# A change to a kernel

A Trainium2 kernel in raw Bass. Each change is traced through the code before it is run; then its result is given, and at the end why.

## The inputs

From the reference program:

~~~python
kernel_name = 'mk_flamingo_gated_d2_seqx_r8_0a5cc0'
~~~

The reference program's inputs, by name, type and shape:

~~~text
x: float32 [16, 64, 512]
ctx_4096: float32 [16, 64, 512]
mask_BxSxS2_ff0: float32 [16, 64, 64]
g_xattn: float32 [2]
g_ffn: float32 [2]
L0_xattn_wq: float32 [512, 4096]
L0_xattn_wk: float32 [512, 1024]
L0_xattn_wv: float32 [512, 1024]
L0_xattn_wo: float32 [4096, 512]
L0_ffn_Wg: float32 [1376, 512]
L0_ffn_Wu: float32 [1376, 512]
L0_ffn_Wd: float32 [512, 1376]
L1_xattn_Wq: float32 [64, 64]
L1_xattn_bq: float32 [64]
L1_xattn_Wk: float32 [64, 64]
L1_xattn_bk: float32 [64]
L1_xattn_Wv: float32 [64, 64]
L1_xattn_bv: float32 [64]
L1_ffn_W_base: float32 [512, 512]
L1_ffn_b_base: float32 [512]
L1_ffn_lora_A: float32 [16, 8, 512]
L1_ffn_lora_B: float32 [16, 512, 8]
L1_ffn_router_W: float32 [16, 512]
L1_ffn_router_b: float32 [16]
L1_ffn_domain_prior: float32 [16]
L1_ffn_active: int32 [4]
~~~

## The kernel

This version passes the check below. Parts that the changes do not touch are left out, as marked.

~~~python
from contextlib import ExitStack
import numpy as np
import concourse.bass as bass
from concourse import mybir
ALU = mybir.AluOpType
ACT = mybir.ActivationFunctionType
F32 = mybir.dt.float32
F32R = mybir.dt.float32r
BF16 = mybir.dt.bfloat16
I32 = mybir.dt.int32
AX_X = mybir.AxisListType.X
P = 128
B, S, D = 16, 64, 512
NT = B * S // P
DC = D // P
HQ, HKV, DH = 32, 8, 128
# ... lines 17 to 21 left out
FT = -(-F // P)
FL = F - (FT - 1) * P
FGROUPS = [(0, 512), (512, 512), (1024, F - 1024)]
NFG = len(FGROUPS)
AREA = 2 * DC * B * S + 6 * DC * DH + 2 * DC * B * S
assert 2 * FT * D <= AREA - 2 * DC * B * S
def f32(ap):
    return ap.bitcast(F32)
# ... lines 30 to 37 left out
class Ctx:
    def __init__(self, nc, stack):
        self.nc, self.stack = nc, stack
    def sb(self, name, shape, dt=F32, stack=None):
        return (stack or self.stack).enter_context(self.nc.sbuf_tensor(name, shape, dt))
    def ps(self, name, shape, dt=F32, stack=None):
        return (stack or self.stack).enter_context(self.nc.psum_tensor(name, shape, dt))
    def sem(self, name):
        return self.stack.enter_context(self.nc.semaphore(name))
# ... lines 47 to 50 left out
def attention_block(cx, K, x_dram, ctx_dram, mask_dram, wq_dram, wk_dram, wv_dram, wo_dram, trig_dram,
                    ffn_dram):
    nc = cx.nc
    with ExitStack() as st:
        def sb(name, shape, dt=F32):
            return cx.sb(name, shape, dt, st)
# ... lines 57 to 91 left out
        sem = cx.sem
# ... lines 93 to 120 left out
        s_av = sem("s_av")
# ... lines 122 to 204 left out
        def _(pe):
# ... lines 206 to 219 left out
            def item(G, pos, part):
# ... lines 221 to 232 left out
                if kind in "kv":
                    hf, w = ITEMS[pos][1], int(kind == "v")
                    wh, wl, ah, al = wkv_hi[w], wkv_lo[w], ctxT_hi, ctxT_lo
                    cols = slice(0, DH)
                else:
# ... lines 238 to 240 left out
                    cols = slice(h * DH, (h + 1) * DH)
# ... lines 242 to 302 left out
            def slot(g, last, jp, u, U, items):
# ... lines 304 to 318 left out
                for tl in range(2):
                    for par in range(2):
                        rows = slice(par * S, (par + 1) * S)
                        mm = pe.matmul(av[par][:, tl * P:(tl + 1) * P], v_nat[rows, 2 * u + tl, :],
                                       probT[rows, tl, :], start=True, stop=True)
                mm.then_inc(s_av, 1)
# ... lines 325 to 333 left out
        def _(act):
            def wq_piece(par, nth, c):
                if c == 0:
                    act.wait_ge(s_wq_in[par], 16 * (nth + 1))
                act.copy(wq_hi[par][:, c, :], wq_raw[:, par, c, :]).then_inc(s_wq_hi, 1)
            def wo_piece(par, nth, c):
                if c == 0:
                    act.wait_ge(s_wo_in[par], 16 * (nth + 1))
                h, cols = c // 2, slice((c % 2) * 256, (c % 2 + 1) * 256)
                act.copy(wo_hi[par][:, h, cols], wo_raw[:, par, h, cols]).then_inc(s_wo_hi, 1)
            def wkv_piece(G, which):
                act.wait_ge(s_wkv_in, 32 * (G + 1))
                act.copy(wkv_hi[which][:, :, :], wkv_raw[which][:, :, :]).then_inc(s_wkv_hi, 1)
# ... lines 347 to 352 left out
            def evacuate(G, pos):
                bankp, stream = proj[pos % 2], NI * G + pos
                if ITEMS[pos][0] == "v":
                    act.wait_ge(s_proj, stream + 1)
                    act.copy(vT[:, :], bankp[:, :]).then_inc(s_proj_read, 1)
                else:
# ... lines 359 to 364 left out
                    act.copy(rope_swap[64:128, rp, :], bankp[0:64, :]).then_inc(s_proj_read, 1)
# ... lines 366 to 399 left out
            def body(g, last):
                for jp, u, U, items in slots(g, last):
# ... lines 402 to 410 left out
                    act.wait_ge(s_av, U + 1)
# ... lines 412 to 429 left out
        def _(dve):
            def lo_tile(n):
# ... lines 432 to 434 left out
                dve.tensor_tensor(out=lo[:, :, t * P:(t + 1) * P],
                                  in0=bank[4 + n % 4][:, :].rearrange("p (c t) -> p c t", c=DC),
                                  in1=f32(hi[:, :, t * P:(t + 1) * P]), op=ALU.subtract).then_inc(s_tr_lo, 1)
# ... lines 438 to 449 left out
            def normalise_tiles(tiles):
                for t in tiles:
                    if t >= 2:
                        dve.wait_ge(s_tr, NT + t - 1)
                    dve.tensor_scalar(xn[t % 2][:, :], K.x[:, t, :], meanvar[:, t, 0:1], rstd[:, t:t + 1],
                                      ALU.subtract, ALU.mult).then_inc(s_xn, 1)
# ... lines 456 to 459 left out
            def times_cos(G, pos):
# ... lines 461 to 464 left out
                dve.tensor_tensor(out=rope_cos[:, rp, :].rearrange("p (b s) -> p b s", s=S),
                                  in0=proj[pos % 2][:, :].rearrange("p (b s) -> p b s", s=S),
                                  in1=cos_b, op=ALU.mult).then_inc(s_cos, 1)
            def soft_first(U, u):
# ... lines 469 to 477 left out
                dve.tensor_tensor(out=pr, in0=pr, in1=row_max[:, u % 2, :].unsqueeze(2).to_broadcast([P, 4, S]),
                                  op=ALU.subtract).then_inc(s_soft, 1)
# ... lines 480 to 485 left out
            def accumulate(T, t, last_pair):
                dve.wait_ge(s_wo, T + 1)
                if last_pair:
                    dve.wait_ge(K.s_res, 2 * t + 2)
                    dve.scalar_tensor_tensor(out=K.x[:, t, :], in0=wo_ps[t % 2][:, :], scalar=K.gate[:, 0:1],
                                             in1=K.x[:, t, :], op0=ALU.mult, op1=ALU.add).then_inc(s_acc, 1)
# ... lines 492 to 507 left out
            dve.sem_inc(s_acc, 2)
# ... lines 509 to 512 left out
            def slot(g, last, jp, u, U, items):
# ... lines 514 to 520 left out
                for par in range(2):
                    dve.tensor_tensor(out=oT_lo[:, :, :, par, :],
                                      in0=av[par][:, 0:2 * P].rearrange("p (t h q) -> p t h q", t=2, h=2),
                                      in1=f32(oT_hi[:, :, :, par, :]), op=ALU.subtract).then_inc(s_oT_lo, 1)
# ... lines 525 to 537 left out
        def _(pool):
            def lo_piece(hi, lo, raw, s_hi, s_lo, value):
                pool.wait_ge(s_hi, value)
                pool.tensor_tensor(out=lo, in0=raw, in1=f32(hi), op=ALU.subtract).then_inc(s_lo, 1)
# ... lines 542 to 544 left out
            def wo_piece(par, j, c):
                h, cols = c // 2, slice((c % 2) * 256, (c % 2 + 1) * 256)
# ... lines 547 to 565 left out
            def rotate(G, pos):
# ... lines 567 to 569 left out
                pool.tensor_tensor(out=sw, in0=sw, in1=sin_b, op=ALU.mult).then_inc(s_rope, 1)
# ... lines 571 to 578 left out
            def add_gated(t):
                pool.wait_ge(s_acc, 2 + 2 * (4 * NPAIR - 2 * UNITS) + t + 1)
                pool.tensor_tensor(out=K.acc[:, t, :], in0=K.acc[:, t, :], in1=K.gate[:, 0:1].to_broadcast([P, D]),
                                   op=ALU.mult).then_inc(K.s_res, 1)
# ... lines 583 to 585 left out
            def normalise(U, u):
                pr = prob[u % 2][:, :, :, :].rearrange("p t b k -> p (t b) k")
                pool.wait_ge(s_soft, 5 * U + 5)
                pool.tensor_tensor(out=pr, in0=pr, in1=row_inv[:, u % 2, :].unsqueeze(2).to_broadcast([P, 4, S]),
                                   op=ALU.mult).then_inc(s_prob, 1)
# ... lines 591 to 622 left out
def ffn_weights(cx, K, W, load_next):
    nc = cx.nc
    with ExitStack() as tmp:
        def sb(name, shape, dt=F32):
            return cx.sb(name, shape, dt, tmp)
# ... lines 628 to 643 left out
        D_PIECES = [(r, lo, n) for r in range(DC) for lo, n in FGROUPS]
        NTILE = 2 * FT
        assert FT // 2 - 1 == DC
        def tiles(eng, step, per_pair=None):
            for w in range(2):
# ... lines 649 to 653 left out
                for r in range(FT - 3, FT):
                    b, rows = (w + r) % 2, P if r < FT - 1 else FL
# ... lines 656 to 659 left out
        with nc.Block() as block:
# ... lines 661 to 679 left out
            def _(dve):
                def scales(w, amax, scale, inv):
                    dve.tensor_scalar(scale, amax, 1.0 / W_QMAX, SCALE_MIN, ALU.mult, ALU.max).then_inc(s_scale, 1)
# ... lines 683 to 689 left out
                for s in (s_quant, s_T_dve):
                    dve.sem_inc(s, 2)
# ... lines 692 to 742 left out
            def _(act):
# ... lines 744 to 750 left out
                def shift_d(m):
                    r, lo, cols = D_PIECES[m]
                    shift(NTILE + m, m % 2, raw_d[:, r, lo:lo + cols], inv_d[:, r:r + 1], P, cols)
                act.sem_inc(s_shift, 2)
                act.sem_inc(s_S_sb, 2)
                act.sem_inc(s_T_act, 2)
                act.wait_ge(s_scale, 2)
                shift_w(0, 0, 0, P)
                def step(w, r, b, rows, nxt):
# ... lines 760 to 766 left out
                    act.copy(W.row[w][:, bass.ds(r * P, rows)], bankS[b][:, 0:rows]).then_inc(s_S_sb, 1)
                    if b == 1:
                        act.copy(W.T[w][:, :, bass.ds(r * P, rows)], bankT[b][:, 0:DC, 0:rows]).then_inc(s_T_act, 2)
                tiles(act, step)
                for m, (r, lo, cols) in enumerate(D_PIECES):
                    if m + 1 < len(D_PIECES):
                        shift_d(m + 1)
                    if m % NFG == 0:
                        act.wait_ge(s_T, NTILE + m + 3)
                        act.copy(W.row_d[:, r * P:(r + 1) * P], bankS[r % 2][:, 0:P]).then_inc(s_S_sb, 1)
            @block.tensor
            def _(pe):
                pe.wait_ge(K.s_ident, 3)
                pe.sem_inc(s_T, 2)
# ... lines 781 to 810 left out
def ffn_block(cx, K, W):
    nc = cx.nc
    with ExitStack() as st:
        def sb(name, shape, dt=F32):
            return cx.sb(name, shape, dt, st)
        def sb2(name, shape, dt=F32):
            return [sb(f"{name}{i}", shape, dt) for i in range(2)]
# ... lines 818 to 836 left out
        sem = cx.sem
# ... lines 838 to 866 left out
        with nc.Block() as block:
            @block.vector
            def _(dve):
                def front_scale(t, i):
                    v = NF * t
                    dve.tensor_scalar(xn[i][:, :], row(K.x, t), meanvar[:, bass.ds(t, 1), 0], rstd[:, bass.ds(t, 1)],
                                      ALU.subtract, ALU.mult).then_inc(s_front, 1)
# ... lines 874 to 890 left out
                def output(t, i):
                    dve.wait_ge(s_down, t + 1)
                    dve.wait_ge(s_add, t + 1)
                    dve.scalar_tensor_tensor(out=y[i][:, :], in0=down_ps[:, :], scalar=h_gate[i][:, :],
                                             in1=W.row_d[:, :], op0=ALU.mult, op1=ALU.mult).then_inc(s_out, 1)
# ... lines 896 to 907 left out
                dve.sem_inc(s_out, 1)
# ... lines 909 to 924 left out
            def _(pool):
                def make_h(t, i, n):
# ... lines 927 to 929 left out
                    pool.tensor_tensor(out=h[i][:, lo:lo + w], in0=gate[b][:, 0:w], in1=up[b][:, 0:w],
                                       op=ALU.mult).then_inc(s_h, 1)
                pool.sem_inc(s_add, 2)
# ... lines 933 to 947 left out
            def _(act):
# ... lines 949 to 952 left out
                def xT_copy(t, i):
                    act.wait_ge(s_xT, t + 1)
                    act.copy(xqT[i][:, :, :], xT_ps[:, 0:DC, :]).then_inc(s_xT_sb, 1)
# ... lines 956 to 959 left out
                def hT_copy(t, i):
# ... lines 961 to 963 left out
                    act.copy(hqT[i][0:FL, FT - 1, :], hT_ps[1][0:FL, FT - 9, :]).then_inc(s_hT_sb, 1)
# ... lines 965 to 968 left out
                def h_int(t, i):
                    act.wait_ge(s_h_shift, t + 1)
                    act.activation(hq[i][:, :], h_shift[:, :], ACT.Copy, bias=-MAGIC).then_inc(s_hq, 1)
                def x_int(t, i):
                    act.wait_ge(s_x_shift, t + 1)
                    act.activation(xq[i][:, :], x_shift[i][:, :], ACT.Copy, bias=-MAGIC).then_inc(s_xq, 1)
                act.sem_inc(s_hT_sb, 1)
# ... lines 976 to 1045 left out
                run_tiles(pe, body)
                h_transpose(NT - 1, 1)
                down(NT - 1, 1)
# ... lines 1049 to 1054 stand in the diff
class Raw1:
    pass
def block1_raw(cx, st):
    R = Raw1()
    def sb(name, shape, dt=F32):
        return cx.sb(name, shape, dt, st)
    R.qkv = [sb(f"l1_raw{i}", [S, S]) for i in range(3)]
    R.base = sb("l1_raw_base", [P, DC, D])
    R.a = sb("l1_raw_a", [P, D])
    R.b = sb("l1_raw_b", [P, DC, P])
    R.r = sb("l1_raw_r", [E_ALL, D])
    R.rb, R.prior = sb("l1_raw_rb", [E_ALL, 1]), sb("l1_raw_prior", [E_ALL, 1])
    R.act_i = sb("l1_act_i", [P, E_ACT], I32)
    R.s_in = cx.sem("s_l1_in")
    R.n_loads = 6 + 6 + E_ALL + 3 + 1
    return R
def load_block1(sp, W, R, a):
    def load(dst, src):
        sp.dma_start(dst, src).then_inc(R.s_in, 16)
# ... lines 1074 to 1079 left out
    for h in range(2):
        rows = slice(h * S, (h + 1) * S)
# ... lines 1082 to 1086 left out
    for i, name in enumerate(("L1_xattn_Wq", "L1_xattn_Wk", "L1_xattn_Wv")):
        load(R.qkv[i][:, :], a[name])
    load(R.act_i[:, :], a["L1_ffn_active"].partition_broadcast(P))
def block1_weights(cx, K, W, R, ctx_dram):
    nc = cx.nc
    with ExitStack() as tmp:
        def sb(name, shape, dt=F32):
            return cx.sb(name, shape, dt, tmp)
        spread = [sb(f"l1_spread{i}", [E_ALL, P]) for i in range(2)]
        act_f = sb("l1_act_f", [P, E_ACT])
        act_neg = sb("l1_act_neg", [P, E_ACT])
# ... lines 1098 to 1104 stand in the diff
        stats, var_eps = sb("l1_stats", [P, NT, 6]), sb("l1_var_eps", [P, NT])
        s_stat = cx.sem("s_l1_stat")
        ps = [cx.ps(f"l1w_ps{i}", [P, 512], F32, tmp) for i in range(8)]
        s_zero, s_in, n_loads = cx.sem("s_l1_zero"), R.s_in, R.n_loads
        s_iota, s_sel = cx.sem("s_l1_iota"), cx.sem("s_l1_sel")
        s_mm, s_ev, s_lo, s_ln = cx.sem("s_l1_mm"), cx.sem("s_l1_ev"), cx.sem("s_l1_lo"), cx.sem("s_l1_ln")
        with nc.Block() as block:
            @block.gpsimd
            def _(pool):
                for i in range(3):
                    pool.memset(W.qkv[i][:, :], 0.0).then_inc(s_zero, 1)
                pool.iota(rank_i[:, :], pattern=[[1, RANK]], base=0, channel_multiplier=0).then_inc(s_iota, 1)
# ... lines 1117 to 1125 left out
            def _(dve):
                dve.wait_ge(s_in, 16 * n_loads)
                dve.wait_ge(s_iota, 2)
                dve.tensor_copy(act_f[:, :], R.act_i[:, :]).then_inc(s_sel, 1)
                dve.tensor_copy(rank_f[:, :], rank_i[:, :]).then_inc(s_sel, 1)
                dve.tensor_copy(part_f[:, :], part_i[:, :]).then_inc(s_sel, 1)
                dve.wait_ge(s_sel, 3)
                dve.tensor_scalar(act_neg[:, :], act_f[:, :], 0.0, float(E_ALL), ALU.is_lt, ALU.mult
                                  ).then_inc(s_sel, 1)
                dve.wait_ge(s_sel, 4)
                dve.tensor_tensor(out=act_neg[:, :], in0=act_f[:, :], in1=act_neg[:, :], op=ALU.add
                                  ).then_inc(s_sel, 1)
                dve.wait_ge(s_sel, 5)
                dve.tensor_scalar(act_f[:, :], act_neg[:, :], 0.0, float(E_ALL - 1), ALU.max, ALU.min
                                  ).then_inc(s_sel, 1)
                dve.wait_ge(s_sel, 6)
                dve.tensor_scalar(sel_e[:, :], act_f[0:E_ALL, :], part_f[0:E_ALL, :], None, ALU.is_equal
                                  ).then_inc(s_sel, 1)
                dve.scalar_tensor_tensor(out=want[:, :, :], in0=act_f[:, :].unsqueeze(2).to_broadcast([P, E_ACT, RANK]),
# ... lines 1145 to 1152 stand in the diff
                dve.wait_ge(K.s_gate, 1)
                dve.tensor_scalar(W.base_row[:, :], W.base_row[:, :], K.gate[:, 3:4], None, ALU.mult
                                  ).then_inc(s_sel, 1)
# ... lines 1156 to 1163 left out
                for c in range(DC):
                    dve.wait_ge(s_ev, c + 1)
                    dve.tensor_tensor(out=W.base_lo[:, c, :], in0=ps[c][:, :], in1=f32(W.base_hi[:, c, :]),
                                      op=ALU.subtract).then_inc(s_lo, 1)
                dve.wait_ge(s_ev, DC + 1)
                dve.tensor_tensor(out=W.low_lo[:, :, :], in0=ps[4][:, 0:DC * NLOW].rearrange("p (c n) -> p c n", c=DC),
                                  in1=f32(W.low_hi[:, :, :]), op=ALU.subtract).then_inc(s_lo, 1)
# ... lines 1171 to 1176 stand in the diff
                pe.wait_ge(K.s_ident, 3)
                for c in range(DC):
                    for o in range(DC):
                        mm = pe.transpose(ps[c][:, o * P:(o + 1) * P], R.base[:, o, c * P:(c + 1) * P], K.ident[:, :])
# ... lines 1181 to 1187 stand in the diff
                for i in range(2):
                    mm = pe.matmul(ps[5][:, i * E_ACT:(i + 1) * E_ACT], spread[i][:, :], sel_e[:, :], start=True, stop=True)
                mm.then_inc(s_mm, 1)
                for c in range(DC):
                    mm = pe.transpose(ps[6][:, c * P:(c + 1) * P], R.b[:, c, :], K.ident[:, :])
                mm.then_inc(s_mm, 1)
                for i in range(3):
# ... lines 1195 to 1201 stand in the diff
                    act.wait_ge(s_mm, c + 1)
                    act.copy(W.base_hi[:, c, :], ps[c][:, :]).then_inc(s_ev, 1)
                act.wait_ge(s_mm, DC + 1)
                act.copy(W.low_hi[:, :, :], ps[4][:, 0:DC * NLOW].rearrange("p (c n) -> p c n", c=DC)).then_inc(s_ev, 1)
                act.wait_ge(s_mm, DC + 3)
                act.copy(bT[:, :], ps[6][:, :]).then_inc(s_ev, 1)
                act.wait_ge(s_mm, DC + 4)
                act.wait_ge(s_zero, 3)
                for i in range(3):
                    for h in range(2):
                        rows = slice(h * S, (h + 1) * S)
# ... lines 1213 to 1219 stand in the diff
        def sb(name, shape, dt=F32):
            return cx.sb(name, shape, dt, st)
        def sb2(name, shape, dt=F32):
            return [sb(f"{name}{i}", shape, dt) for i in range(2)]
        stats, meanvar = sb("b_stats", [P, NT, 6]), sb("b_meanvar", [P, NT, 2])
        var_eps, rstd = sb("b_var_eps", [P, NT]), sb("b_rstd", [P, NT])
# ... lines 1226 to 1232 stand in the diff
        e = [area.take(f"b_e{i}", [P, D]) for i in range(4)]
        eT = [area.take(f"b_eT{i}", [P, DC, D]) for i in range(2)]
        x3 = sb2("b_x3", [P, D])
        x3n = sb("b_x3n", [P, D])
        x3T_hi, x3T_lo = sb("b_x3T_hi", [P, DC, P], F32R), sb("b_x3T_lo", [P, DC, P], F32R)
        x3_stats, x3_mv, x3_ve, x3_rstd = sb("b_x3_stats", [P, 6]), sb("b_x3_mv", [P, 2]), sb("b_x3_ve", [P, 1]), sb("b_x3_rstd", [P, 1])
# ... lines 1239 to 1246 stand in the diff
        av_ps = cx.ps("av_ps", [P, D], F32, st)
        qkv_ps = cx.ps("qkv_ps", [P, D], F32, st)
        y_ps = cx.ps("y_ps", [P, D], F32, st)
        misc_ps = cx.ps("misc_ps", [P, D], F32, st)
        sem = cx.sem
        s_stat, s_rstd = sem("s_b_stat"), sem("s_b_rstd")
# ... lines 1253 to 1262 left out
        s_eT_sb = sem("s_b_eT_sb")
        s_av = sem("s_b_av")
        s_x3 = sem("s_b_x3")
        s_x3_rstd = sem("s_b_x3_rstd")
        s_x3T = sem("s_b_x3T")
        s_x3T_hi, s_x3T_lo = sem("s_b_x3T_hi"), sem("s_b_x3T_lo")
# ... lines 1269 to 1275 stand in the diff
        s_store = [sem(f"s_b_store{i}") for i in range(2)]
        def run_tiles(eng, body):
# ... lines 1278 to 1282 left out
        def qk_bank(t, which):
            return y_ps if which == 1 and isinstance(t, int) and t == 0 else qkv_ps
        def row(tensor, t):
            return tensor[:, bass.ds(t, 1), :].rearrange("p a d -> p (a d)")
        with nc.Block() as block:
            @block.tensor
            def _(pe):
                def q_or_k(t, i, which):
                    if which == 0:
                        pe.wait_ge(K.s_ctx_again, 16)
                    if not (isinstance(t, int) and t == 0):
                        pe.wait_ge(s_qkv_sb, 3 * t + which)
                    pe.matmul(qk_bank(t, which)[:, :], W.qkv[which][:, :], row(K.acc, t), start=True, stop=True
                              ).then_inc(s_qkv, 1)
                def v_item(t, i):
                    pe.wait_ge(s_qkv_sb, 3 * t + 2)
                    pe.wait_ge(s_xn, t + 1)
                    for c in range(DC):
                        mm = pe.matmul(qkv_ps[:, c * P:(c + 1) * P], xn[i][:, c * P:(c + 1) * P], W.qkv[2][:, :],
# ... lines 1302 to 1315 stand in the diff
                    pe.wait_ge(s_w, m + 1)
                    if not (isinstance(m, int) and m < 2):
                        pe.wait_ge(s_eT_sb, m - 1)
# ... lines 1319 to 1334 stand in the diff
                    pe.wait_ge(s_zT_sb, t + 1)
                    for c in range(DC):
                        mm = pe.transpose(misc_ps[:, c * P:(c + 1) * P], x3n[:, c * P:(c + 1) * P], K.ident[:, :])
                    mm.then_inc(s_x3T, 1)
                def base(t, i):
                    pe.wait_ge(s_x3T_lo, t + 1)
                    pe.wait_ge(s_res, t + 1)
                    for c in range(DC):
                        mm = mm3(pe, misc_ps[:, 0:NZ + E_ACT], x3T_hi[:, c, :], x3T_lo[:, c, :], W.low_hi[:, c, :],
                                 W.low_lo[:, c, :], c == 0, c == DC - 1)
                    mm.then_inc(s_y, 1)
                def base_part(chunks):
                    for c in chunks:
                        mm3(pe, y_ps[:, :], x3T_hi[:, c, :], x3T_lo[:, c, :], W.base_hi[:, c, :], W.base_lo[:, c, :],
# ... lines 1349 to 1355 stand in the diff
                    pe.matmul(y_ps[:, :], zT[:, :], W.low_b[:, :], start=False, stop=True).then_inc(s_lora, 1)
                def early(t, i):
# ... lines 1358 to 1360 left out
                def body(t, i, first, last):
                    for n in range(NB):
                        logits(t, i, n)
                        if not first and n == 7:
                            z_T(t - 1)
                        if n >= 2:
# ... lines 1367 to 1376 stand in the diff
                            if n == 2:
                                q_or_k(t + 1, 1 - i, 0)
                            if n == 4:
                                q_or_k(t + 1, 1 - i, 1)
                        if not first:
# ... lines 1382 to 1388 left out
                                base_part([2, 3])
                                lora(t - 1)
# ... lines 1391 to 1400 stand in the diff
                z_T(t)
                lora(t)
            @block.vector
            def _(dve):
# ... lines 1405 to 1413 left out
                def normalise(t, i):
                    dve.tensor_scalar(xn[i][:, :], row(K.x, t), meanvar[:, bass.ds(t, 1), 0], rstd[:, bass.ds(t, 1)],
                                      ALU.subtract, ALU.mult).then_inc(s_xn, 1)
                def lo_q(t, i):
                    dve.wait_ge(s_qk_hi, 2 * t + 1)
                    for par in range(2):
                        own, other = slice(par * S, (par + 1) * S), slice((1 - par) * S, (2 - par) * S)
                        op = dve.scalar_tensor_tensor(out=q_stack[i][par][other, :], in0=qkv_ps[own, :],
                                                      scalar=W.bias[own, 0:1], in1=f32(q_stack[i][par][own, :]),
                                                      op0=ALU.add, op1=ALU.subtract)
                    op.then_inc(s_qkv_sb, 1)
                def lo_k(t, i):
# ... lines 1426 to 1432 stand in the diff
                    dve.wait_ge(s_qkv, 3 * t + 3)
                    dve.tensor_tensor(out=v[i][:, :, :], in0=qkv_ps[:, :].rearrange("p (c n) -> p c n", c=DC),
                                      in1=W.bv_row[:, :].unsqueeze(1).to_broadcast([P, DC, P]), op=ALU.add
                                      ).then_inc(s_qkv_sb, 1)
                def row_max(t, n):
                    dve.wait_ge(s_r, NB * t + n + 1)
                    dve.tensor_reduce(out=neg_max[:, n:n + 1], in_=r_ps[n % 2][:, :], op=ALU.max, axis=AX_X, negate=True
                                      ).then_inc(s_max, 1)
                def reciprocal(t, n):
                    dve.wait_ge(s_e, NB * t + n + 1)
# ... lines 1443 to 1449 stand in the diff
                    dve.bn_stats(x3_stats[:, :], x3[i][:, :]).then_inc(s_x3, 1)
                    dve.wait_ge(s_x3, w + 2)
# ... lines 1452 to 1455 left out
                def x3_normalise(t, i):
                    dve.wait_ge(s_x3_rstd, t + 1)
                    dve.tensor_scalar(x3n[:, :], x3[i][:, :], x3_mv[:, 0:1], x3_rstd[:, :], ALU.subtract, ALU.mult
                                      ).then_inc(s_x3, 1)
                def x3_lo(t):
                    dve.wait_ge(s_x3T_hi, t + 1)
                    dve.tensor_tensor(out=x3T_lo[:, :, :], in0=misc_ps[:, :].rearrange("p (c n) -> p c n", c=DC),
                                      in1=f32(x3T_hi[:, :, :]), op=ALU.subtract).then_inc(s_x3T_lo, 1)
                def route(t):
                    w = 5 * t
                    dve.wait_ge(s_y, t + 1)
                    dve.tensor_tensor(out=logit[:, :], in0=misc_ps[:, NZ:NZ + E_ACT], in1=W.logit_row[:, :], op=ALU.add
                                      ).then_inc(s_z, 1)
                    dve.wait_ge(s_z, w + 1)
                    dve.tensor_reduce(out=neg_lmax[:, :], in_=logit[:, :], op=ALU.max, axis=AX_X, negate=True
                                      ).then_inc(s_z, 1)
                def route_end(t):
                    w = 5 * t
                    dve.wait_ge(s_alpha, t + 1)
                    dve.reciprocal(linv[:, :], lsum[:, :]).then_inc(s_z, 1)
# ... lines 1476 to 1484 stand in the diff
                    dve.wait_ge(s_store[i], 8 * t + (8 if i else 16))
# ... lines 1486 to 1491 stand in the diff
                normalise(0, 0)
                lo_k(0, 0)
                def body(t, i, first, last):
                    for n in range(NB):
# ... lines 1496 to 1498 left out
                        if not first:
# ... lines 1500 to 1512 left out
                        if n == 3 and not first:
                            x3_normalise(t - 1, 1 - i)
                        reciprocal(t, n)
                        if not first:
                            if n == 2:
                                residual(t - 1, 1 - i)
                            if n == 4:
                                x3_lo(t - 1)
# ... lines 1521 to 1526 stand in the diff
                residual(t, 1)
                x3_normalise(t, 1)
# ... lines 1529 to 1534 stand in the diff
                def hi_q(t, i):
                    act.wait_ge(s_qkv, 3 * t + 1)
                    for par in range(2):
                        own = slice(par * S, (par + 1) * S)
                        op = act.activation(q_stack[i][par][own, :], qkv_ps[own, :], ACT.Identity, bias=W.bias[own, 0:1])
                    op.then_inc(s_qk_hi, 1)
                def hi_k(t, i, par):
                    k_ps = qk_bank(t, 1)
                    act.wait_ge(s_qkv, 3 * t + 2)
                    own = slice(par * S, (par + 1) * S)
                    for rows in (own, slice((1 - par) * S, (2 - par) * S)):
                        op = act.activation(k_twice[i][par][rows, :], k_ps[own, :], ACT.Identity, bias=W.bias[own, 1:2])
                    if par == 1:
                        op.then_inc(s_qk_hi, 1)
                def exps(t, n):
                    m = NB * t + n
                    act.wait_ge(s_max, m + 1)
                    if not (isinstance(m, int) and m < 4):
                        act.wait_ge(s_eT, m - 3)
                    act.activation(e[n % 4][:, :], r_ps[n % 2][:, :], ACT.Exp, bias=neg_max[:, n:n + 1],
                                   accum_out=total[:, n:n + 1]).then_inc(s_e, 1)
# ... lines 1556 to 1563 stand in the diff
                    act.copy(x3T_hi[:, :, :], misc_ps[:, :].rearrange("p (c n) -> p c n", c=DC)).then_inc(s_x3T_hi, 1)
                def route_exp(t):
                    act.wait_ge(s_z, 5 * t + 2)
                    act.activation(logit[:, :], logit[:, :], ACT.Exp, bias=neg_lmax[:, :], accum_out=lsum[:, :]
# ... lines 1568 to 1575 stand in the diff
                def copy_before(t, n, first):
                    if n >= 2:
                        copy_T(t, n - 2)
                    elif not first:
                        copy_T(t - 1, NB + n - 2)
                def body(t, i, first, last):
                    for n in range(NB):
                        copy_before(t, n, first)
                        exps(t, n)
                        if not first:
# ... lines 1586 to 1598 left out
                copy_T(t, NB - 2)
                copy_T(t, NB - 1)
# ... lines 1601 to 1603 left out
            @block.gpsimd
            def _(pool):
                def std(part, steps):
# ... lines 1607 to 1612 stand in the diff
                    pool.wait_ge(s_inv, m + 1)
                    pool.tensor_tensor(out=e[n % 4][:, :], in0=e[n % 4][:, :],
                                       in1=inv_total[:, n:n + 1].to_broadcast([P, D]), op=ALU.mult).then_inc(s_w, 1)
# ... lines 1616 to 1642 left out
            def _(sp):
# ... lines 1644 to 1648 left out
                for i in range(2):
                    sp.sem_inc(s_store[i], 16)
# ... lines 1651 to 1657 left out
def setup_block(cx, K, gx_dram, gf_dram):
    nc = cx.nc
    K.x = cx.sb("x_res", [P, NT, D])
    K.acc = cx.sb("acc", [P, NT, D])
    K.area_base = nc.sbuf_base
    cx.sb("area", [P, AREA])
    first = Area(nc, K.area_base, 4 * AREA)
    K.raw = [first.take(f"w_raw{i}", [P, FT, D]) for i in range(2)]
    first.used = 4 * (AREA - 2 * DC * B * S)
    K.raw_d = first.take("w_raw_d", [P, DC, F])
    K.s_w_in = [cx.sem(f"s_w_in{i}") for i in range(3)]
    K.w_amax = cx.sb("w_amax", [P, 2, FT])
    K.s_w_amax = cx.sem("s_w_amax_g")
    K.meanvar, K.rstd = cx.sb("meanvar_ffn", [P, NT, 2]), cx.sb("f_rstd", [P, NT])
    K.s_res = cx.sem("s_res")
    K.ident = cx.sb("ident", [P, P])
    K.ident_b = cx.sb("ident_b", [P, P], BF16)
    K.minus_half = cx.sb("minus_half", [P, NT])
    K.log_eps = cx.sb("log_eps", [P, 1])
    K.s_ctx_again = cx.sem("s_ctx_again")
    K.gate = cx.sb("gate", [P, 4])
    K.s_ident = cx.sem("s_ident")
    K.s_gate_in = cx.sem("s_gate_in")
    K.s_gate = cx.sem("s_gate")
    with nc.Block() as block:
        @block.gpsimd
        def _(pool):
            pool.memset(K.ident[:, :], 0.0).then_inc(K.s_ident, 1)
# ... lines 1686 to 1691 left out
            pool.tensor_copy(K.ident_b[:, :], K.ident[:, :]).then_inc(K.s_ident, 1)
# ... lines 1693 to 1698 left out
def build(nc, a):
    with ExitStack() as stack:
        cx, K = Ctx(nc, stack), Keep()
# ... lines 1702 to 1705 left out
        with ExitStack() as st1:
            W1 = Keep()
            W1.qkv = [cx.sb(f"l1_qkv{i}", [P, P], F32, st1) for i in range(3)]
            W1.base_hi = cx.sb("l1_base_hi", [P, DC, D], F32R, st1)
# ... lines 1710 to 1716 stand in the diff
            W1.bv_row = cx.sb("l1_bv_row", [P, P], F32, st1)
            with ExitStack() as st:
                W = Keep()
# ... lines 1720 to 1723 left out
                with ExitStack() as raw:
                    raw1 = block1_raw(cx, raw)
                    ffn_weights(cx, K, W, lambda sp: load_block1(sp, W1, raw1, a))
# ... lines 1727 to 1748 left out
~~~

## The check

Each version is built for the chip and then run in the instruction-level simulator with its race detector on. The run must end, and the outputs must be finite and agree with the reference within bounds. A version can fail by a data race, a semaphore race, a deadlock, NaN or inf, wrong values, a read of memory that it has not written, or a refusal by the build. The simulator fills memory that was never written with NaN and refuses most reads of bytes that still belong to an earlier tile.

## Change 1, to the kernel above

~~~diff
--- before.py
+++ after.py
@@ -1049,6 +1049,7 @@
 E_ALL, E_ACT, RANK = 16, 4, 8
 NZ = E_ACT * RANK
 NLOW = NZ + E_ACT
+ZREP = P // NZ
 LORA_SCALING = 2.0
 LOG_EPS = 1e-12
 NB = 8
@@ -1098,7 +1099,7 @@
         rank_i, rank_f = sb("l1_rank_i", [P, RANK], I32), sb("l1_rank_f", [P, RANK])
         part_i, part_f = sb("l1_part_i", [P, 1], I32), sb("l1_part_f", [P, 1])
         want = sb("l1_want", [P, E_ACT, RANK])
-        sel = sb("l1_sel", [P, NZ])
+        sel = sb("l1_sel", [P, ZREP, NZ])
         sel_e = sb("l1_sel_e", [E_ALL, E_ACT])
         bT = sb("l1_bT", [P, D])
         log_prior = sb("l1_log_prior", [P, E_ACT])
@@ -1145,8 +1146,9 @@
                                          scalar=float(RANK), in1=rank_f[:, :].unsqueeze(1).to_broadcast([P, E_ACT, RANK]),
                                          op0=ALU.mult, op1=ALU.add).then_inc(s_sel, 1)
                 dve.wait_ge(s_sel, 8)
-                dve.tensor_scalar(sel[:, :], want[:, :, :].rearrange("p j r -> p (j r)"), part_f[:, :], None,
-                                  ALU.is_equal).then_inc(s_sel, 1)
+                dve.tensor_scalar(sel[:, :, :],
+                                  want[:, :, :].rearrange("p j r -> p (j r)").unsqueeze(1).to_broadcast([P, ZREP, NZ]),
+                                  part_f[:, :], None, ALU.is_equal).then_inc(s_sel, 1)
                 dve.wait_ge(s_in, 16 * n_loads)
                 dve.tensor_copy(spread[0][:, :], R.rb[:, :].to_broadcast([E_ALL, P])).then_inc(s_sel, 1)
                 dve.tensor_copy(spread[1][:, :], R.prior[:, :].to_broadcast([E_ALL, P])).then_inc(s_sel, 1)
@@ -1171,6 +1173,10 @@
                 dve.wait_ge(s_ln, 1)
                 dve.tensor_tensor(out=W.logit_row[:, :], in0=ps[5][:, 0:E_ACT], in1=log_prior[:, :], op=ALU.add
                                   ).then_inc(s_lo, 1)
+                dve.wait_ge(s_ev, DC + 3)
+                low = slice(P // 2, P)
+                dve.scalar_tensor_tensor(out=W.low_b[low, :], in0=ps[6][low, :], scalar=LORA_SCALING,
+                                         in1=f32(W.low_b[low, :]), op0=ALU.mult, op1=ALU.subtract).then_inc(s_lo, 1)
             @block.tensor
             def _(pe):
                 pe.wait_ge(s_in, 16 * n_loads)
@@ -1181,7 +1187,7 @@
                     mm.then_inc(s_mm, 1)
                 pe.wait_ge(s_sel, 11)
                 for c in range(DC):
-                    pe.matmul(ps[4][:, c * NLOW:c * NLOW + NZ], R.a[:, c * P:(c + 1) * P], sel[:, :], start=True, stop=True)
+                    pe.matmul(ps[4][:, c * NLOW:c * NLOW + NZ], R.a[:, c * P:(c + 1) * P], sel[:, 0, :], start=True, stop=True)
                     mm = pe.matmul(ps[4][:, c * NLOW + NZ:(c + 1) * NLOW], R.r[:, c * P:(c + 1) * P], sel_e[:, :],
                                    start=True, stop=True)
                 mm.then_inc(s_mm, 1)
@@ -1195,7 +1201,8 @@
                     mm = pe.transpose(ps[7][0:S, i * S:(i + 1) * S], R.qkv[i][:, :], K.ident[0:S, 0:S])
                 mm.then_inc(s_mm, 1)
                 pe.wait_ge(s_ev, DC + 2)
-                pe.matmul(ps[6][0:NZ, :], sel[:, :], bT[:, :], start=True, stop=True).then_inc(s_mm, 1)
+                pe.matmul(ps[6][:, :], sel[:, :, :].rearrange("p a n -> p (a n)"), bT[:, :], start=True, stop=True
+                          ).then_inc(s_mm, 1)
             @block.scalar
             def _(act):
                 for c in range(DC):
@@ -1213,7 +1220,7 @@
                         act.copy(W.qkv[i][rows, rows], ps[7][0:S, i * S:(i + 1) * S])
                 act.activation(log_prior[:, :], ps[5][:, E_ACT:2 * E_ACT], ACT.Ln, bias=K.log_eps[:, :]).then_inc(s_ln, 1)
                 act.wait_ge(s_mm, DC + 5)
-                act.mul(W.low_b[:, :], ps[6][0:NZ, :], LORA_SCALING).then_inc(s_ev, 1)
+                act.mul(W.low_b[:, :], ps[6][:, :], LORA_SCALING).then_inc(s_ev, 1)
 def block1(cx, K, W, out_dram):
     nc = cx.nc
     with ExitStack() as st:
@@ -1226,7 +1233,7 @@
         xn = sb2("b_xn", [P, D])
         q_stack = [sb2(f"b_q_stack{i}", [P, D], F32R) for i in range(2)]
         k_twice = [sb2(f"b_k_twice{i}", [P, D], F32R) for i in range(2)]
-        k_lo = sb2("b_k_lo", [P, D], F32R)
+        k_lo = [sb2(f"b_k_lo{i}", [P, D], F32R) for i in range(2)]
         v = sb2("b_v", [P, DC, P])
         neg_max, total, inv_total = sb("b_neg_max", [P, NB]), sb("b_total", [P, NB]), sb("b_inv", [P, NB])
         area = Area(nc, K.area_base, 4 * AREA)
@@ -1239,8 +1246,8 @@
         pad = sb("b_pad", [P, 1])
         logit, neg_lmax, lsum, linv = sb("b_logit", [P, E_ACT]), sb("b_neg_lmax", [P, 1]), sb("b_lsum", [P, 1]), sb("b_linv", [P, 1])
         alpha = sb("b_alpha", [P, E_ACT])
-        z = sb("b_z", [P, E_ACT, RANK])
-        zT = sb("b_zT", [NZ, P])
+        z = sb("b_z", [P, ZREP, E_ACT, RANK])
+        zT = sb("b_zT", [P, P], F32R)
         result = sb2("b_result", [P, D])
         r_ps = [cx.ps(f"r_ps{i}", [P, D], F32, st) for i in range(2)]
         eT_ps = [cx.ps(f"eT_ps{i}", [P, D], F32, st) for i in range(2)]
@@ -1269,7 +1276,8 @@
         s_y = sem("s_b_y")
         s_z = sem("s_b_z")
         s_alpha = sem("s_b_alpha")
-        s_zT, s_zT_sb = sem("s_b_zT"), sem("s_b_zT_sb")
+        s_zT, s_zT_hi, s_zT_sb = sem("s_b_zT"), sem("s_b_zT_hi"), sem("s_b_zT_sb")
+        s_klo_zero = sem("s_b_klo_zero")
         s_lora = sem("s_b_lora")
         s_x3b = sem("s_b_x3b")
         s_res = sem("s_b_res")
@@ -1302,14 +1310,16 @@
                                        start=True, stop=True)
                     mm.then_inc(s_qkv, 1)
                 def logits(t, i, n):
-                    m, par, tb = NB * t + n, n // 4, n % 4
+                    m, par, tb = NB * t + n, n % 2, n // 2
                     if n == 0:
                         pe.wait_ge(s_qkv_sb, 3 * t + 2)
+                        if isinstance(t, int) and t == 0:
+                            pe.wait_ge(s_klo_zero, 4)
                     if not (isinstance(m, int) and m < 2):
                         pe.wait_ge(s_e, m - 1)
-                    own, cols = slice(par * S, (par + 1) * S), slice(tb * P, (tb + 1) * P)
+                    cols = slice(tb * P, (tb + 1) * P)
                     pe.matmul(r_ps[n % 2][:, :], q_stack[i][par][:, cols], k_twice[i][par][:, :], start=True, stop=False)
-                    pe.matmul(r_ps[n % 2][:, :], q_stack[i][par][own, cols], k_lo[i][own, :], start=False, stop=True
+                    pe.matmul(r_ps[n % 2][:, :], q_stack[i][par][:, cols], k_lo[i][par][:, :], start=False, stop=True
                               ).then_inc(s_r, 1)
                 def weights_T(t, n):
                     m = NB * t + n
@@ -1319,16 +1329,18 @@
                     for c in range(DC):
                         mm = pe.transpose(eT_ps[n % 2][:, c * P:(c + 1) * P], e[n % 4][:, c * P:(c + 1) * P], K.ident[:, :])
                     mm.then_inc(s_eT, 1)
-                def attend(t, i, n):
-                    par, tb = n // 4, n % 4
-                    pe.wait_ge(s_eT_sb, NB * t + n + 1)
-                    if n == 0:
+                def attend(t, i, tb):
+                    pe.wait_ge(s_eT_sb, NB * t + 2 * tb + 2)
+                    if tb == 0:
                         pe.wait_ge(s_qkv_sb, 3 * t + 3)
                         if not (isinstance(t, int) and t == 0):
                             pe.wait_ge(s_x3, 5 * t - 4)
-                    ch, cols = slice(par * S, (par + 1) * S), slice(tb * P, (tb + 1) * P)
+                    cols = slice(tb * P, (tb + 1) * P)
                     for c in range(DC):
-                        mm = pe.matmul(av_ps[ch, cols], v[i][:, c, ch], eT[par][:, c, cols], start=(c == 0), stop=(c == DC - 1))
+                        for par in range(2):
+                            ch = slice(par * S, (par + 1) * S)
+                            mm = pe.matmul(av_ps[ch, cols], v[i][:, c, ch], eT[par][:, c, cols],
+                                           start=(c == 0), stop=(c == DC - 1))
                     mm.then_inc(s_av, 1)
                 def x3_T(t, i):
                     pe.wait_ge(s_x3, 5 * t + 5)
@@ -1349,7 +1361,7 @@
                             c == 0, False)
                 def z_T(t):
                     pe.wait_ge(s_z, 5 * t + 5)
-                    pe.transpose(misc_ps[0:NZ, 0:P], z[:, :, :].rearrange("p j r -> p (j r)"), K.ident[:, :]
+                    pe.transpose(misc_ps[:, 0:P], z[:, :, :, :].rearrange("p a j r -> p (a j r)"), K.ident[:, :]
                                  ).then_inc(s_zT, 1)
                 def lora(t):
                     pe.wait_ge(s_zT_sb, t + 2)
@@ -1367,10 +1379,10 @@
                             weights_T(t, n - 2)
                         elif not first:
                             weights_T(t - 1, NB + n - 2)
-                        if n >= 3:
-                            attend(t, i, n - 3)
-                        elif not first:
-                            attend(t - 1, 1 - i, NB + n - 3)
+                        if n in (4, 6):
+                            attend(t, i, n // 2 - 2)
+                        elif n in (0, 2) and not first:
+                            attend(t - 1, 1 - i, n // 2 + 2)
                         if n == 0:
                             v_item(t, i)
                         if not last:
@@ -1391,10 +1403,9 @@
                 run_tiles(pe, body)
                 t = NT - 1
                 weights_T(t, NB - 2)
-                attend(t, 1, NB - 3)
+                attend(t, 1, 2)
                 weights_T(t, NB - 1)
-                attend(t, 1, NB - 2)
-                attend(t, 1, NB - 1)
+                attend(t, 1, 3)
                 x3_T(t, 1)
                 base(t, 1)
                 base_part(range(DC))
@@ -1426,7 +1437,7 @@
                     dve.wait_ge(s_qk_hi, 2 * t + 2)
                     for par in range(2):
                         own = slice(par * S, (par + 1) * S)
-                        op = dve.scalar_tensor_tensor(out=k_lo[i][own, :], in0=qk_bank(t, 1)[own, :], scalar=W.bias[own, 1:2],
+                        op = dve.scalar_tensor_tensor(out=k_lo[i][par][own, :], in0=qk_bank(t, 1)[own, :], scalar=W.bias[own, 1:2],
                                                       in1=f32(k_twice[i][par][own, :]), op0=ALU.add, op1=ALU.subtract)
                     op.then_inc(s_qkv_sb, 1)
                 def add_v(t, i):
@@ -1443,7 +1454,7 @@
                     dve.reciprocal(inv_total[:, n:n + 1], total[:, n:n + 1]).then_inc(s_inv, 1)
                 def residual(t, i):
                     w = 5 * t
-                    dve.wait_ge(s_av, NB * (t + 1))
+                    dve.wait_ge(s_av, NB // 2 * (t + 1))
                     dve.scalar_tensor_tensor(out=x3[i][:, :], in0=av_ps[:, :], scalar=K.gate[:, 1:2], in1=row(K.x, t),
                                              op0=ALU.mult, op1=ALU.add).then_inc(s_x3, 1)
                     dve.wait_ge(s_x3, w + 1)
@@ -1476,9 +1487,18 @@
                     dve.wait_ge(s_z, w + 3)
                     dve.tensor_scalar(alpha[:, :], logit[:, :], linv[:, :], None, ALU.mult).then_inc(s_z, 1)
                     dve.wait_ge(s_z, w + 4)
-                    dve.tensor_tensor(out=z[:, :, :], in0=misc_ps[:, 0:NZ].rearrange("p (j r) -> p j r", j=E_ACT),
-                                      in1=alpha[:, :].unsqueeze(2).to_broadcast([P, E_ACT, RANK]), op=ALU.mult
-                                      ).then_inc(s_z, 1)
+                    dve.tensor_tensor(out=z[:, :, :, :],
+                                      in0=misc_ps[:, 0:NZ].rearrange("p (j r) -> p j r", j=E_ACT).unsqueeze(1)
+                                      .to_broadcast([P, ZREP, E_ACT, RANK]),
+                                      in1=alpha[:, :].unsqueeze(1).unsqueeze(3).to_broadcast([P, ZREP, E_ACT, RANK]),
+                                      op=ALU.mult).then_inc(s_z, 1)
+                def zT_lo(t):
+                    dve.wait_ge(s_zT_hi, t + 1)
+                    for a in (1, 3):
+                        rows = slice(a * NZ, (a + 1) * NZ)
+                        op = dve.tensor_tensor(out=zT[rows, :], in0=misc_ps[rows, 0:P], in1=f32(zT[rows, :]),
+                                               op=ALU.subtract)
+                    op.then_inc(s_zT_sb, 1)
                 def finish(t, i):
                     dve.wait_ge(s_lora, t + 1)
                     dve.wait_ge(s_x3b, t + 1)
@@ -1486,6 +1506,7 @@
                     dve.scalar_tensor_tensor(out=result[i][:, :], in0=y_ps[:, :], scalar=K.gate[:, 3:4], in1=x3[i][:, :],
                                              op0=ALU.mult, op1=ALU.add).then_inc(s_res, 1)
                 dve.sem_inc(s_res, 1)
+                dve.sem_inc(s_zT_sb, 1)
                 statistics([0], 0)
                 lo_q(0, 0)
                 dve.wait_ge(s_rstd, 1)
@@ -1521,6 +1542,7 @@
                             if n == 5:
                                 route(t - 1)
                             if n == 7:
+                                zT_lo(t - 1)
                                 finish(t - 1, 1 - i)
                 run_tiles(dve, body)
                 t = NT - 1
@@ -1529,6 +1551,7 @@
                 x3_lo(t)
                 route(t)
                 route_end(t)
+                zT_lo(t)
                 finish(t, 1)
             @block.scalar
             def _(act):
@@ -1556,8 +1579,8 @@
                 def copy_T(t, n):
                     m = NB * t + n
                     act.wait_ge(s_eT, m + 1)
-                    cols = slice((n % 4) * P, (n % 4 + 1) * P)
-                    act.copy(eT[n // 4][:, :, cols], eT_ps[n % 2][:, :].rearrange("p (c n) -> p c n", c=DC)
+                    cols = slice((n // 2) * P, (n // 2 + 1) * P)
+                    act.copy(eT[n % 2][:, :, cols], eT_ps[n % 2][:, :].rearrange("p (c n) -> p c n", c=DC)
                              ).then_inc(s_eT_sb, 1)
                 def x3_hi(t):
                     act.wait_ge(s_x3T, t + 1)
@@ -1568,8 +1591,7 @@
                                    ).then_inc(s_alpha, 1)
                 def zT_copy(t):
                     act.wait_ge(s_zT, t + 1)
-                    act.copy(zT[:, :], misc_ps[0:NZ, 0:P]).then_inc(s_zT_sb, 1)
-                act.sem_inc(s_zT_sb, 1)
+                    act.copy(zT[:, :], misc_ps[:, 0:P]).then_inc(s_zT_hi, 1)
                 hi_q(0, 0)
                 hi_k(0, 0, 0)
                 hi_k(0, 0, 1)
@@ -1607,6 +1629,9 @@
                     pool.wait_ge(s_stat, steps)
                     pool.tensor_tensor(out=rstd[:, part], in0=var_eps[:, part], in1=K.minus_half[:, part], op=ALU.pow
                                        ).then_inc(s_rstd, 1)
+                for i in range(2):
+                    for par in range(2):
+                        pool.memset(f32(k_lo[i][par][(1 - par) * S:(2 - par) * S, :]), 0.0).then_inc(s_klo_zero, 1)
                 std(slice(0, 1), 3)
                 def weigh(t, n):
                     m = NB * t + n
@@ -1710,7 +1735,7 @@
             W1.base_lo = cx.sb("l1_base_lo", [P, DC, D], F32R, st1)
             W1.low_hi = cx.sb("l1_low_hi", [P, DC, NLOW], F32R, st1)
             W1.low_lo = cx.sb("l1_low_lo", [P, DC, NLOW], F32R, st1)
-            W1.low_b = cx.sb("l1_low_b", [NZ, D], F32, st1)
+            W1.low_b = cx.sb("l1_low_b", [P, D], F32R, st1)
             W1.logit_row = cx.sb("l1_logit_row", [P, E_ACT], F32, st1)
             W1.base_row = cx.sb("l1_base_row", [P, D], F32, st1)
             W1.bias = cx.sb("l1_bias", [P, 2], F32, st1)
~~~

### Trace

1. The hunks, in order.
- `ZREP = P // NZ` = 128 // 32 = 4.
- `sel` grows to [P, 4, 32] and is written through a broadcast of `want`.
- New VectorE op on `W.low_b[64:128]` from `ps[6]`, after `s_ev >= DC + 3`; increments `s_lo`.
- The `ps[4]` matmul reads `sel[:, 0, :]`; the `ps[6]` matmul and `act.mul` cover 128 partitions.
- `k_lo` becomes [i][par], F32R; `z` [P, 4, 4, 8]; `zT` [P, P] F32R; new semaphores `s_zT_hi`, `s_klo_zero`.
- `logits`: `par, tb = n % 2, n // 2`; second matmul over 128 rows.
- `attend` takes `tb`, covers both `par`, 4 calls a tile; `z_T` writes `misc_ps[:, 0:P]`.
- `lo_k` writes `k_lo[i][par][own]`; `residual` waits for 4 a tile.
- `route_end` broadcasts `z`; new `zT_lo`; the preset of `s_zT_sb` moves to VectorE.
- `copy_T` reindexed; `zT_copy` increments `s_zT_hi`.
- GpSimd memsets of the other half of `k_lo` through `f32(...)`.
- `W1.low_b` becomes [P, D] F32R.

2. Weights block, `s_ev`. ScalarE increments: 4 `base_hi` copies (1 to 4), `low_hi` (5), `bT` (6), `act.mul` into `low_b` (7). The new wait is `DC + 3` = 7, so the read of `low_b[low]` follows its write. The `ps[6]` matmul waits `s_ev >= DC + 2` = 6, after `bT` has left `ps[6]`. `act.mul` waits `s_mm >= DC + 5` = 9, the increment on that matmul. VectorE reads `ps[6]` after ScalarE finished with it, so the two engines are never on the bank together. The output is 128 partitions by 512 fp32, one bank. `sel` is still one increment, so `pe.wait_ge(s_sel, 11)` keeps its count.

3. Arithmetic of the low-rank product. After the transpose, `zT` rows 0-31, 32-63, 64-95, 96-127 hold four copies; `zT_lo` turns blocks 1 and 3 into residuals: hi, lo, hi, lo. `low_b` blocks are hi, hi, lo, lo, with lo = 2.0·`ps[6]` − hi. The 128-row contraction gives (hi + lo)·(hi + lo), counted once. `lora` now has two F32R operands and uses both tiles whole. `zT_lo` starts at partitions 32 and 96, one quadrant each, one PSUM input and one SBUF input.

4. `logits`. Does the widened second matmul add a wrong term? `q_stack[i][par]` has hi on `own` and lo on `other`. `k_lo[i][par]` has lo on `own` and zero on `other`, so the product is q_hi·k_lo as before. The memset rows `(1 - par) * S:(2 - par) * S` are 64:128 for par 0 and 0:64 for par 1, disjoint from `own`. All four memsets come first on GpSimd with no wait; `pe.wait_ge(s_klo_zero, 4)` at t = 0, n = 0 covers them. If `run_tiles` passed a non-int t for tile 0 the wait would vanish; its body is left out, but `q_or_k` and `logits` (`m < 2`) use the same test, and `exps` would wait on m − 3 without it. `lo_k` writes `own` before `s_qkv_sb >= 3t + 2`, which `logits` waits for at n = 0.

5. A memset through an F32 view into a tile that a matmul consumes as F32R is new among the printed lines; the printed writers of F32R tiles write them at F32R type. The Trainium skill does not say that a builder refuses it; the value zero is the same under either reading. This remains a risk of refusal, with no printed line that shows one.

6. `eT` indexing. `copy_T(t, n)` writes `eT[n % 2]`, columns of block n // 2, matching `logits`. `attend(t, i, tb)` needs copies n = 2tb and 2tb + 1, so a count of 8t + 2tb + 2, which is the wait. PE schedule for tile t:
- n = 4: tb 0, needs 8t + 2; `weights_T(t, 1)` was issued at n = 3.
- n = 6: tb 1, needs 8t + 4; `weights_T(t, 3)` at n = 5.
- next tile n = 0: tb 2, needs 8t + 6; `weights_T(t, 5)` at n = 7.
- next tile n = 2: tb 3, needs 8t + 8; `weights_T(t, 7)` at next n = 1.
ScalarE issues `copy_T` with the same lag of 2, each before `exps` of that step, so every needed copy depends only on earlier PE work. Tail for t = 7: `weights_T(7, 6)`, `attend(7, 1, 2)` needs 62, `weights_T(7, 7)`, `attend(7, 1, 3)` needs 64, met by the last two `copy_T`.

7. Can `copy_T(t+1, n)` overwrite `eT` that `attend(t)` still reads? Block 3 (n = 6, 7) of tile t+1 waits on `s_eT` from `weights_T(t+1, 6)`, issued at tile t+2, n = 0, long after `attend(t, 3)` at tile t+1, n = 2. Block 2: `weights_T(t+1, 4)` at n = 6, after the attend at n = 0. Block 0: `weights_T(t+1, 0)` at n = 2 of t+1, after the attend at n = 4 of t. The Trainium skill, "TensorE: Matmul & The Clock Gate", states that matmuls complete in program order, which closes this. `v[i]` of tile t is last read at tile t+1, n = 2; `add_v(t+2)` waits `s_qkv >= 3(t+2) + 3` from a later `v_item`.

8. Two open accumulation groups in `av_ps`. par 0 writes partitions 0-63, par 1 writes 64-127, interleaved, each with `start` at c = 0. The Trainium skill, "PSUM — Partial Sum Buffer", states that the first matmul clears bits only on the quadrants it writes and that groups in different quadrants are independent. Both use all 128 contraction rows, so they are column tiles, not row tiles. No bits are lost.

9. `s_av` and `residual`. Four increments a tile; `residual(t)` waits 4(t + 1): 4 for t = 0, 32 for t = 7. VectorE issues `residual(t-1)` at n = 2, after `reciprocal(t, 2)`. That needs `exps(t, 2)`, then `logits(t, 2)`, issued before `attend(t-1, 3)` in PE step n = 2. `weights_T(t, 0)` in that step needs `reciprocal(t, 0)` only. No cycle forms. `attend(t, 0)` at n = 4 waits `s_x3 >= 5t − 4`, the first increment of `residual(t-1)`, so `av_ps` is free before it is rewritten. `row_max(t, 3)` follows the residual, and `logits(t, 4)` needs only `exps(t, 2)`.

10. The `zT` chain for t = 0: `z_T` increments `s_zT` to 1, `zT_copy` waits 1 and increments `s_zT_hi` to 1, `zT_lo` waits 1 and raises `s_zT_sb` from the preset 1 to 2, `lora` waits t + 2 = 2. Preset and increments are now all VectorE's, and the one at value 2 sits on the second op only; VectorE's queue is strict FIFO and the two ops touch disjoint rows. `x3_T(t)` waits `s_zT_sb >= t + 1`, which is `zT_lo(t-1)`, so `misc_ps` is free. `z_T` overwrites the logit columns 32:36, but waits `s_z >= 5t + 5`, after `route` read them. `zT_copy(t+1)` follows `z_T(t+1)`, issued after `lora(t)`. At n = 7 `z_T(t-1)` is issued right after `logits`; `zT_lo` precedes `finish`, which waits on `s_lora`. The exact steps of `lora` and `zT_copy` are left out; `finish` already waited there for the same chain.

11. Space. `k_lo` adds 2 × 2048 = 4096 bytes a partition, `z` 384, `sel` 384; `low_b` and `zT` keep their row bytes. The total cannot be formed from the printed lines.

12. Weighing. No printed line shows a missing wait, a cycle or a wrong term. The open risks are a build refusal over the F32-view memset of `k_lo` or over 4.5 KiB more SBUF, and the first increment of `zT_lo` being absent. The riskiest new access is the 128-row read of `k_lo[i][par]` in `logits`, closed by `pe.wait_ge(s_klo_zero, 4)`. The forecast is a pass.

Verdict before the run: it passes the check (chance of passing: 66 in 100).

### Result

The version failed with a data race.

~~~text
RaceCondition: Serialization hazard (Pool instruction with Q7 core 0 writing SBUF partitions 64-79 then Pool instruction with Q7 core 4 writing SBUF partitions 64-79): the earlier instruction is Pool instruction #471 and engine Pool is only synchronized with Pool instructions through #468 when the current instruction issues; two Q7 cores both reading, or both writing, the same 16 SBUF partitions at the same time can corrupt data and hang the Pool engine (seen on trn2 hardware). Make the Pool engine wait for the earlier instruction's completion before it issues the current one.
Earlier instruction:
I-6237 :  PL Memset out=[dt.float32@b_k_lo10_set+32768:[[512, 64], [1, 512]]] mode=Const constant=0  update:S[s_b_klo_zero]++1
Current instruction:
I-6240 :  PL TensorTensor wait:S[s_b_stat]>=3 out=[dt.float32@b_rstd_set:[[8, 128], [1, 1]]] in=[dt.float32@b_var_eps_set:[[8, 128], [1, 1]], dt.float32@minus_half_set:[[8, 128], [1, 1]]] op=AluOpType.pow  update:S[s_b_rstd]++1
~~~

## Trying a fix

The message pairs two Pool instructions. The earlier, #471, is the memset of k_lo[1][0] at partitions 64 to 127. Q7 cores count from the operand's start partition, so core 0 writes 64-79. The current one is the pow in std(slice(0, 1), 3), which starts at partition 0, so core 4 writes 64-79. It waits only for s_stat >= 3, and Pool is synchronized with itself only through #468. The change put the four memsets before std with no Pool wait; s_klo_zero is awaited by PE alone. The repair must make Pool wait for the memsets' completion before std. All four raise s_klo_zero, so one wait for 4 after the loops also covers k_lo[0][0]. Between the memsets none is needed: cores 0 to 3 serve either half. The other printed Pool compute instructions in this block start at partition 0.

~~~diff
--- before.py
+++ after.py
@@ -1633,4 +1633,5 @@
                     for par in range(2):
                         pool.memset(f32(k_lo[i][par][(1 - par) * S:(2 - par) * S, :]), 0.0).then_inc(s_klo_zero, 1)
+                pool.wait_ge(s_klo_zero, 4)
                 std(slice(0, 1), 3)
                 def weigh(t, n):
~~~

Pool issues the pow only after s_klo_zero has reached 4, when all four memsets have completed, so no core still writes partitions 64-79. The memsets wait for nothing, so the wait cannot close a cycle, and it adds no space or increment. The build and the space already held in the run. What remains is a second fault later in the block, most likely around zT_lo or the left-out steps. A pass is likely. Chance of passing: 87 in 100.

The patched version passed the check.

The pass confirms that Pool's own wait closes the reported hazard and that no second fault was behind it in the check; the patched version was not run on a chip. The patch cures the fault and keeps the whole change. It gives up the overlap of `std(slice(0, 1), 3)` with the memsets, including the two on rows 0:64, whose cores agree with those of `std`.

## Why change 1 failed

The deciding rule comes from the message: two Q7 cores must not both read, or both write, the same 16 partitions at once, here even in different tensors. The Trainium skill, "GPSIMD Engine Reference", agrees that consecutive Pool instructions are no barrier between cores. Before the change no memset stood here, and the printed Pool compute instructions of this block start at partition 0, so each core kept its own partitions. On trn2 such a meeting has been seen to corrupt data and hang the engine, as the message says; whether it happens depends on timing.

The trace in hindsight. Step 4 stopped short: "All four memsets come first on GpSimd with no wait; `pe.wait_ge(s_klo_zero, 4)` at t = 0, n = 0 covers them." It followed the memsets to their TensorE reader only. No step visited `std(slice(0, 1), 3)`, although the printed code shows `rstd` as `[P, NT]` and `pool.wait_ge(s_stat, steps)` as the only printed wait in `std`.

Step 12's "No printed line shows a missing wait" is therefore false, and its list of open risks leaves this hazard out. Its other risks (the F32-view memset, SBUF space, the single `zT_lo` increment) all stand in the patched version, which passes. Its 4.5 KiB is loose: 4096 + 384 = 4480 bytes in `block1`, and 384 more for `sel` elsewhere. Step 9's "needs `reciprocal(t, 0)` only" omits the waits on `s_w` and `s_eT_sb`.

To carry over. When a change adds a GpSimd compute instruction, compare its start partition with those of the GpSimd compute instructions before and after it, in any tensor. Where different Q7 cores would both read, or both write, the same 16 partitions, or one would read what another wrote, GpSimd must have waited for the earlier instruction's completion before it issues the later one. A wait placed on another engine does not by itself order the Pool queue.
